# A change to a kernel

A Trainium2 kernel in Tile. Each change is traced through the code before it is run; then its result is given, and at the end why.

## The inputs

From the reference program:

~~~python
kernel_name = 'mk_conv_preact_d4_conv_nchw32_c1f305'
~~~

The reference program's inputs, by name, type and shape:

~~~text
x: float32 [8, 32, 256, 256]
L0_conv_w1r: float32 [32, 32, 32, 32]
L0_conv_w1i: float32 [32, 32, 32, 32]
L0_conv_w2r: float32 [32, 32, 32, 32]
L0_conv_w2i: float32 [32, 32, 32, 32]
L0_conv_bias: float32 [1, 32, 1, 1]
L1_conv_kernel: float32 [5, 5]
L2_conv_weight_ih: float32 [96, 96]
L2_conv_bias_ih: float32 [96]
L2_conv_weight_hh: float32 [96, 32]
L2_conv_bias_hh: float32 [96]
L3_conv_W: float32 [32, 160, 1, 1]
L3_conv_b: float32 [32]
~~~

## The kernel

This version passes the check below. Parts that the changes do not touch are left out, as marked.

~~~python
from contextlib import ExitStack
import numpy as np
import concourse.bass as bass
import concourse.tile as tile
from concourse import mybir
from concourse._compat import with_exitstack
F32 = mybir.dt.float32
AF = mybir.ActivationFunctionType
ALU = mybir.AluOpType
AX = mybir.AxisListType
PSUM = bass.MemoryType.PSUM
DRAM = bass.MemoryType.DRAM
P = 128
B, C, H, W = 8, 32, 256, 256
NG = 16
KM = 32
# ... lines 17 to 22 stand in the diff
    nc = tc.nc
    k = Consts()
    for name in ("fh", "fw", "gw", "eh", "ident", "ident32", "shift", "pair"):
        t = pool.tile(list(d[name].shape), F32, name=f"c_{name}")
        nc.sync.dma_start(out=t, in_=d[name])
        setattr(k, name, t)
    k.mean = pool.tile([P, P], F32, name="c_mean")
    nc.vector.memset(k.mean, 1.0 / P)
    k.mhalf = pool.tile([P, NG], F32, name="c_mhalf")
    nc.vector.memset(k.mhalf, -0.5)
    return k
def finish_stats(tc, pool, psum, k, mv, n, lhsT, tag, ptag="stat", pbufs=1):
    nc = tc.nc
    sq = pool.tile([P, n], F32, name=f"sq_{tag}", tag=f"sq_{tag}")
    nc.vector.tensor_tensor(sq, mv[:, :, 0], mv[:, :, 0], ALU.mult)
    nc.vector.tensor_tensor(mv[:, :, 1], mv[:, :, 1], sq, ALU.add)
    ps = psum.tile([P, n, 2], F32, name=f"stat_{tag}", tag=ptag, bufs=pbufs)
    nc.tensor.matmul(ps, lhsT=lhsT, rhs=mv, start=True, stop=True)
    st = pool.tile([P, n, 2], F32, name=f"st_{tag}", tag=f"st_{tag}")
    nc.vector.tensor_copy(st, ps)
    sq2 = pool.tile([P, n], F32, name=f"sq2_{tag}", tag=f"sq2_{tag}")
    nc.vector.tensor_tensor(sq2, st[:, :, 0], st[:, :, 0], ALU.mult)
    ve = pool.tile([P, n], F32, name=f"ve_{tag}", tag=f"ve_{tag}")
    nc.vector.tensor_tensor(ve, st[:, :, 1], sq2, ALU.subtract)
    nc.vector.tensor_scalar(ve, ve, 0.0, EPS, ALU.max, ALU.add)
    nc.gpsimd.tensor_tensor(st[:, :, 1], ve, k.mhalf[:, :n], ALU.pow)
    return st, ve
def forward_dft(tc, k, d, xfd):
    nc = tc.nc
    x = d["x"]
    CH = 8
    with ExitStack() as ctx:
        xp = ctx.enter_context(tc.tile_pool(name="a1x", bufs=4))
        wk = ctx.enter_context(tc.tile_pool(name="a1w", bufs=2))
        sm = ctx.enter_context(tc.tile_pool(name="a1s", bufs=3))
        ps = ctx.enter_context(tc.tile_pool(name="a1p", bufs=2, space=PSUM))
        ng = CH // 2
        units = [(b, c0) for b in range(B) for c0 in range(0, C, CH)]
        held = {}
        def prepare(u):
            b, c0 = units[u]
            xt = xp.tile([P, 2, CH, W], F32, name=f"xa_{u}", tag="xa")
            for ht in range(2):
                nc.sync.dma_start(
                    out=xt[:, ht],
                    in_=x[b, c0 : c0 + CH, ht * P : (ht + 1) * P, :].rearrange("c p w -> p c w"),
                )
            bs = sm.tile([P, ng, 2, 6], F32, name=f"bs_{u}", tag="bs")
            mv = sm.tile([P, ng, 2], F32, name=f"mv_{u}", tag="mv")
            for g in range(ng):
                for ht in range(2):
                    nc.vector.bn_stats(bs[:, g, ht, :], xt[:, ht, 2 * g : 2 * g + 2, :])
                nc.vector.bn_aggr(mv[:, g, :], bs[:, g])
            st, _ = finish_stats(tc, sm, ps, k, mv, ng, k.mean, "a1")
            for g in range(ng):
                nc.vector.tensor_scalar(
                    xt[:, :, 2 * g : 2 * g + 2, :],
                    xt[:, :, 2 * g : 2 * g + 2, :],
                    st[:, g, 0:1],
                    st[:, g, 1:2],
                    ALU.subtract,
                    ALU.mult,
                )
            held[u] = xt
        def transform(u, s2):
            c0, xt = units[u][1], held.pop(u)
            y = wk.tile([P, 2, 2, CH, KH], F32, name=f"y_{u}", tag="y")
            for q in range(2):
                for wt in range(2):
                    yp = ps.tile([P, 4, 2 * KH], F32, name=f"yp_{u}_{q}_{wt}", tag="yp", bufs=4)
                    for i in range(4):
                        for ht in range(2):
                            nc.tensor.matmul(
                                yp[:, i, :],
                                lhsT=xt[:, ht, 4 * q + i, wt * P : (wt + 1) * P],
                                rhs=k.fh[:, ht, :],
                                start=(ht == 0),
                                stop=(ht == 1),
                            )
                    nc.scalar.copy(
                        y[:, wt, :, 4 * q : 4 * q + 4, :],
                        yp.rearrange("p i (s k) -> p s i k", s=2),
                    )
            sp = ps.tile([P, CH, KH], F32, name=f"sp_{u}", tag="sp")
            for wt in range(2):
                for cs in range(2):
                    nc.tensor.matmul(
                        sp,
                        lhsT=k.fw[:, wt, cs, :],
                        rhs=y[:, wt, cs],
                        start=(wt == 0 and cs == 0),
                        stop=(wt == 1 and cs == 1),
# ... lines 115 to 117 left out
        for u, (b, c0) in enumerate(units):
            if u + 1 < len(units):
                prepare(u + 1)
            if c0 == 0:
                s2 = wk.tile([P, C, KH], F32, name=f"s2_{b}", tag="s2")
            transform(u, s2)
            if c0 + CH == C:
# ... lines 125 to 131 left out
def mix_modes(tc, d, xfd, smd):
    nc = tc.nc
    KC = 4
    HY = KM // 2
    with ExitStack() as ctx:
        wp = ctx.enter_context(tc.tile_pool(name="mw", bufs=3))
        one = ctx.enter_context(tc.tile_pool(name="m1", bufs=1))
        ps = ctx.enter_context(tc.tile_pool(name="mp", bufs=4, space=PSUM))
        xf = one.tile([P, 2, B, KM, KH], F32, name="xf")
        for s in range(2):
            for ri in range(2):
                p0 = 64 * s + 32 * ri
                for ro in range(2):
                    nc.sync.dma_start(out=xf[p0 : p0 + 32, ro], in_=xfd[s, ri ^ ro])
            p0 = 64 * s + 32
            nc.vector.tensor_scalar_mul(xf[p0 : p0 + 32, 0], xf[p0 : p0 + 32, 0], -1.0)
        sm = one.tile([P, 2 * B, HY, KM], F32, name="sm")
        ws = ((d["w1r"], d["w1i"]), (d["w2r"], d["w2i"]))
        n = 0
        for k0 in range(0, KM, KC):
            wt = wp.tile([P, C, KC * KM], F32, name=f"wt_{k0}", tag="wt")
            for s in range(2):
                for ri in range(2):
                    p0 = 64 * s + 32 * ri
                    nc.sync.dma_start(
                        out=wt[p0 : p0 + 32],
                        in_=ws[s][ri][:, :, k0 : k0 + KC, :].rearrange("i o x y -> i o (x y)"),
                    )
            for kp in range(0, KC, 2):
                for s in range(2):
                    r0 = 64 * s
                    mp = ps.tile([P, 2 * B, HY, 2], F32, name=f"mp_{k0}_{kp}_{s}", tag="mp")
                    for yh in range(2):
                        c0 = r0 + 32 * yh
                        for yl in range(HY):
                            ky = yh * HY + yl
                            for j in range(2):
                                kx = k0 + kp + j
                                nc.tensor.matmul(
                                    mp[c0 : c0 + 32, :, yl, j],
                                    lhsT=wt[r0 : r0 + 64, :, (kp + j) * KM + ky],
                                    rhs=xf[r0 : r0 + 64, :, :, ky, kx if s == 0 else KM - kx],
# ... lines 174 to 176 left out
                    dst = sm[r0 : r0 + 64, :, :, k0 + kp : k0 + kp + 2]
                    if n % 2:
                        nc.scalar.copy(dst, mp[r0 : r0 + 64])
                    else:
                        nc.vector.tensor_copy(dst, mp[r0 : r0 + 64])
                    n += 1
        for s in range(2):
            for yh in range(2):
                p0 = 64 * s + 32 * yh
                for ro in range(2):
                    nc.sync.dma_start(
                        out=smd[ro, yh, :, :, :, s, :].rearrange("b y o x -> o (b y) x"),
                        in_=sm[p0 : p0 + 32, ro * B : (ro + 1) * B].rearrange("o b y x -> o (b y) x"),
                    )
def inverse_and_conv(tc, k, d, smd, x2d, stb):
    nc = tc.nc
    x = d["x"]
    CH = 8
    HP = H + 4
    NX = 3
    with ExitStack() as ctx:
        one = ctx.enter_context(tc.tile_pool(name="a2c", bufs=1))
        xp = ctx.enter_context(tc.tile_pool(name="a2x", bufs=3))
        wk = ctx.enter_context(tc.tile_pool(name="a2w", bufs=3))
        sm = ctx.enter_context(tc.tile_pool(name="a2s", bufs=4))
        ps = ctx.enter_context(tc.tile_pool(name="a2p", bufs=2, space=PSUM))
        bias = one.tile([P, C], F32, name="bias0")
        nc.sync.dma_start(out=bias, in_=d["b0"].partition_broadcast(P))
        kb = one.tile([P, 25], F32, name="kb")
        nc.sync.dma_start(out=kb, in_=d["k1"].partition_broadcast(P))
        band = one.tile([P, 5, 192], F32, name="band")
        for dh in range(5):
            for j in range(5):
                kk = kb[:, 5 * dh + j : 5 * dh + j + 1]
                src = k.shift[:, j : j + 192]
                if j == 0:
                    nc.vector.tensor_scalar_mul(band[:, dh, :], src, kk)
                else:
                    nc.vector.scalar_tensor_tensor(band[:, dh, :], src, kk, band[:, dh, :], ALU.mult, ALU.add)
        xns = []
        for i in range(NX):
            t = one.tile([P, 2, 2, HP], F32, name=f"xn_{i}")
            nc.vector.memset(t, 0.0)
            xns.append(t)
        units = [(b, g) for b in range(B) for g in range(NG)]
        chunks, spectra, x1s = {}, {}, {}
        def load(b, c0):
            t = xp.tile([P, 2, CH, W], F32, name=f"xb_{b}_{c0}", tag="xb")
# ... lines 225 to 230 left out
            if c0 == 0:
                t = xp.tile([64, C, 2 * KM], F32, name=f"spec_{b}", tag="spec", bufs=2)
# ... lines 233 to 235 left out
                    )
                spectra[b] = t
        def first(u):
            b, g = units[u]
            c0 = 2 * g // CH * CH
            if (b, c0) not in chunks:
                load(b, c0)
            xt, spec = chunks[b, c0], spectra[b]
            tp = ps.tile([P, 2, W], F32, name=f"tp_{u}", tag="tp")
            for i in range(2):
                for r in range(2):
                    nc.tensor.matmul(
                        tp[64 * r : 64 * r + 64, i, :],
                        lhsT=spec[:, 2 * g + i, :],
                        rhs=k.gw[:, r, :],
                        start=True,
                        stop=True,
                    )
            tt = wk.tile([P, 2, W], F32, name=f"tt_{u}", tag="tt", bufs=2)
            nc.scalar.copy(tt, tp)
            x1 = wk.tile([P, 2, 2, H], F32, name=f"x1_{u}", tag="x1")
            bs = sm.tile([P, 2, 6], F32, name=f"bs1_{u}", tag="bs1")
            for wt in range(2):
                up = ps.tile([P, 2, H], F32, name=f"up_{u}_{wt}", tag="up")
                for i in range(2):
                    nc.tensor.matmul(
                        up[:, i, :], lhsT=tt[:, i, wt * P : (wt + 1) * P], rhs=k.eh, start=True, stop=False
                    )
                    for ht in range(2):
                        nc.tensor.matmul(
                            up[:, i, ht * P : (ht + 1) * P],
                            lhsT=xt[:, ht, (2 * g + i) % CH, wt * P : (wt + 1) * P],
                            rhs=k.ident,
                            start=False,
                            stop=(ht == 1),
                        )
                for i in range(2):
                    nc.scalar.activation(
                        x1[:, wt, i, :], up[:, i, :], AF.Identity, bias=bias[:, 2 * g + i : 2 * g + i + 1]
                    )
                nc.vector.bn_stats(bs[:, wt, :], x1[:, wt])
            mv = sm.tile([P, 1, 2], F32, name=f"mv1_{u}", tag="mv1")
            nc.vector.bn_aggr(mv[:, 0, :], bs)
            st, _ = finish_stats(tc, sm, ps, k, mv, 1, k.mean, "a2")
            nc.vector.tensor_scalar(
                xns[u % NX][:, :, :, 2 : 2 + H], x1, st[:, 0, 0:1], st[:, 0, 1:2], ALU.subtract, ALU.mult
            )
            x1s[u] = x1
        def second(u):
            b, g = units[u]
            xn, x1 = xns[u % NX], x1s.pop(u)
            vp = [ps.tile([P, 2, H], F32, name=f"vp_{u}_{wt}", tag="vp", bufs=3) for wt in range(2)]
            def own(wt, dh):
                nc.tensor.matmul(
                    vp[wt],
                    lhsT=band[:, dh, 32:160],
                    rhs=xn[:, wt, :, dh : dh + H],
                    start=(dh == 0),
                    stop=(dh == 4),
                )
            for wt in range(2):
                for dh in range(4):
                    own(wt, dh)
            for dh in range(5):
                nc.tensor.matmul(
                    vp[0][96:128],
                    lhsT=band[0:32, dh, 0:32],
                    rhs=xn[0:32, 1, :, dh : dh + H],
                    start=False,
                    stop=False,
                )
                nc.tensor.matmul(
                    vp[1][0:32],
                    lhsT=band[96:128, dh, 160:192],
                    rhs=xn[96:128, 0, :, dh : dh + H],
                    start=False,
                    stop=False,
                )
            for wt in range(2):
                own(wt, 4)
# ... lines 316 to 338 stand in the diff
        for u in range(n):
            if u + 1 < n:
                first(u + 1)
            stats[u] = second(u)
            if u >= 1:
                third(u - 1, stats.pop(u - 1))
        third(n - 1, stats.pop(n - 1))
def recurrence(tc, k, d, x2d, x3d, ckd, stb, mv3):
    nc = tc.nc
# ... lines 348 to 481 stand in the diff
        op = ctx.enter_context(tc.tile_pool(name="co", bufs=3))
        ps = ctx.enter_context(tc.tile_pool(name="cp", bufs=2, space=PSUM))
        w3 = one.tile([P, 5, C], F32, name="w3")
        b3 = one.tile([P, 1], F32, name="b3")
        for j in range(4):
# ... lines 487 to 504 stand in the diff
        for i in range(4):
            q = slice(32 * i, 32 * i + 32)
            nc.vector.tensor_copy(sel[q, :, i], shift[q])
        bp = ps.tile([P, 2, 4], F32, name="bp", tag="o0")
        nc.tensor.matmul(
            bp.rearrange("p b i -> p (b i)"),
            lhsT=wsum.rearrange("p j o -> p (j o)"),
            rhs=sel.rearrange("p b i -> p (b i)"),
            start=True,
            stop=True,
# ... lines 515 to 540 stand in the diff
        for bi in range(NB - 1, -1, -1):
            if bi > 0:
# ... lines 543 to 585 stand in the diff
                ot = op.tile([P, 4, 2 * H], F32, name=f"ot_{bi}_{b2}", tag="ot")
                for i in range(4):
                    nc.scalar.activation(ot[:, i], pts[i], AF.Identity, bias=bres[:, b2, i : i + 1])
                nc.scalar.dma_start(out=out[bi, b2], in_=ot)
@with_exitstack
def kernel_body(ctx: ExitStack, tc: tile.TileContext, d: dict, out: bass.AP):
# ... lines 592 to 604 stand in the diff
    recurrence(tc, k, d, x2d, x3d, ckd, stb, mv3)
    maxima_and_mix(tc, k, d, x3d, ckd, mv3, out)
def constants():
    n = np.arange(256)
    kh = np.arange(KH)
    ky = np.arange(KM)
    def angle(f, t):
        return 2.0 * np.pi * (np.outer(f, t) % 256) / 256.0
    a = angle(n, kh)
    fh = np.concatenate([np.cos(a), np.sin(a)], 1).reshape(2, P, 2 * KH).transpose(1, 0, 2)
    b = angle(n, ky)
    co, si = np.cos(b), np.sin(b)
    fw = np.stack([np.concatenate([co, -si, co, -si], 1), np.concatenate([-si, -co, si, co], 1)], 1)
    fw = fw.reshape(2, P, 2, P).transpose(1, 0, 2, 3)
    c = np.where(ky == 0, 1.0, 2.0)[:, None] / (H * W)
    co, si = np.cos(b).T * c, np.sin(b).T * c
    gw = np.concatenate([np.stack([co, si], 1), np.stack([-si, co], 1)], 0)
    f = np.concatenate([np.arange(KM), np.arange(-KM, 0)])
    e = angle(f, n)
    eh = np.concatenate([np.cos(e), -np.sin(e)], 0)
# ... lines 625 to 632 stand in the diff
    a = {name: np.asarray(v) for name, v in inputs.items()}
    laid = {
        "x": a["x"],
        "w1r": a["L0_conv_w1r"],
        "w1i": a["L0_conv_w1i"],
        "w2r": a["L0_conv_w2r"],
        "w2i": a["L0_conv_w2i"],
        "b0": a["L0_conv_bias"].reshape(C),
        "k1": a["L1_conv_kernel"].reshape(25),
        "wihT": a["L2_conv_weight_ih"].T,
        "bih": np.tile(a["L2_conv_bias_ih"].reshape(3, C).T, (4, 1)),
        "whhT": a["L2_conv_weight_hh"].T,
        "bhh": np.tile(a["L2_conv_bias_hh"].reshape(3, C).T, (4, 1)),
        "w3T": a["L3_conv_W"].reshape(C, 5 * C).T,
        "b3": a["L3_conv_b"],
    }
    return {name: np.ascontiguousarray(v) for name, v in laid.items()} | constants()
def kernel(**inputs):
    import concourse.bacc as _bacc
    from concourse.bass_utils import run_bass_kernel_spmd as _run
    nc = _bacc.Bacc("TRN2", target_bir_lowering=False, num_devices=1)
    arrays, d = {}, {}
    for name, a in arrays_of(inputs).items():
        arrays[f"in_{name}_dram"] = a
        d[name] = nc.dram_tensor(
            f"in_{name}_dram", a.shape, mybir.dt.from_np(a.dtype), kind="ExternalInput"
        ).ap()
    out = nc.dram_tensor("out_0_dram", (W // 8, 2, P, 4, 2 * H), F32, kind="ExternalOutput").ap()
# ... lines 661 to 665 stand in the diff
~~~

## The check

Each version is built for the chip and then run in the instruction-level simulator with its race detector on. The run must end, and the outputs must be finite and agree with the reference within bounds. A version can fail by a data race, a semaphore race, a deadlock, NaN or inf, wrong values, a read of memory that it has not written, or a refusal by the build. The simulator fills memory that was never written with NaN and refuses most reads of bytes that still belong to an earlier tile. Tile gives a tile its slot at its first write; tiles of one tag take their slots in the order in which the code first writes them, while other ready work may be reordered; a deadlock over slots is found when the kernel is built.

## Change 1, to the kernel above

~~~diff
--- before.py
+++ after.py
@@ -17,6 +17,8 @@
 KH = KM + 1
 EPS = 1e-5
 BIG = 3.0e38
+A = 4
+Q = H // A
 class Consts:
     pass
 def load_consts(tc, pool, d):
@@ -316,23 +318,31 @@
             x2 = wk.tile([P, 2, 2, H], F32, name=f"x2_{u}", tag="x2")
             bs = sm.tile([P, 2, 6], F32, name=f"bs2_{u}", tag="bs2")
             for wt in range(2):
-                nc.vector.tensor_tensor(x2[:, wt], vp[wt], x1[:, wt], ALU.add)
+                for i in range(2):
+                    nc.vector.tensor_tensor(
+                        x2[:, wt, i].rearrange("p (a q) -> p a q", a=A),
+                        vp[wt][:, i].rearrange("p (q a) -> p a q", a=A),
+                        x1[:, wt, i].rearrange("p (q a) -> p a q", a=A),
+                        ALU.add,
+                    )
                 nc.vector.bn_stats(bs[:, wt, :], x2[:, wt])
             for wt in range(2):
-                nc.gpsimd.dma_start(
-                    out=x2d[b, 2 * g : 2 * g + 2, wt * P : (wt + 1) * P, :].rearrange("c p h -> p c h"),
-                    in_=x2[:, wt],
-                )
+                for i in range(2):
+                    nc.sync.dma_start(
+                        out=x2d[b, :, 2 * g + i, wt * P : (wt + 1) * P, :].rearrange("a p q -> p a q"),
+                        in_=x2[:, wt, i].rearrange("p (a q) -> p a q", a=A),
+                    )
             return bs
         def third(u, bs):
             b, g = units[u]
             mv = sm.tile([P, 1, 2], F32, name=f"mv2_{u}", tag="mv2")
             nc.vector.bn_aggr(mv[:, 0, :], bs)
             st, _ = finish_stats(tc, sm, ps, k, mv, 1, k.mean, "a3")
-            col = (b % 4) * C + 2 * g
-            nc.vector.tensor_copy(
-                stb[:, b // 4, :, col : col + 2], st[:, 0, :].unsqueeze(2).to_broadcast([P, 2, 2])
-            )
+            for kind in range(2):
+                nc.vector.tensor_copy(
+                    stb[:, kind, b, :, 2 * g : 2 * g + 2],
+                    st[:, 0, kind : kind + 1].unsqueeze(2).to_broadcast([P, A, 2]),
+                )
         n = len(units)
         stats = {}
         first(0)
@@ -348,134 +358,184 @@
     WB = 8
     NB = W // WB
     NH = 4
+    NC = 2
+    BC = B // NC
     with ExitStack() as ctx:
         one = ctx.enter_context(tc.tile_pool(name="bc", bufs=1))
-        blk = ctx.enter_context(tc.tile_pool(name="bb", bufs=3))
+        blk = ctx.enter_context(tc.tile_pool(name="bb", bufs=2))
         wk = ctx.enter_context(tc.tile_pool(name="bw", bufs=2))
-        ps = ctx.enter_context(tc.tile_pool(name="bp", bufs=2, space=PSUM))
-        wih = one.tile([P, 3, 3, P], F32, name="wih")
-        whh = one.tile([P, 3, P], F32, name="whh")
-        nc.vector.memset(wih, 0.0)
-        nc.vector.memset(whh, 0.0)
-        for j in range(4):
-            q = slice(32 * j, 32 * j + 32)
-            for t in range(3):
-                nc.sync.dma_start(
-                    out=wih[q, t, :, q],
-                    in_=d["wihT"][32 * t : 32 * t + 32, :].rearrange("c (g o) -> c g o", g=3),
-                )
-            nc.sync.dma_start(out=whh[q, :, q], in_=d["whhT"].rearrange("c (g o) -> c g o", g=3))
+        ps = ctx.enter_context(tc.tile_pool(name="bp", bufs=1, space=PSUM))
+        def rows(i):
+            return slice(32 * i, 32 * i + 32)
+        wih = one.tile([P, 3, 3, C], F32, name="wih")
+        whh = one.tile([P, 3, C], F32, name="whh")
+        wmain = one.tile([P, 3, P], F32, name="wmain")
+        nc.vector.memset(wmain, 0.0)
+        for i in range(A):
+            nc.sync.dma_start(out=wih[rows(i)], in_=d["wihT"].rearrange("(t c) (g o) -> c t g o", t=3, g=3))
+            nc.sync.dma_start(out=whh[rows(i)], in_=d["whhT"].rearrange("c (g o) -> c g o", g=3))
+            for j in range(A):
+                if abs(i - j) < 2 and (i, j) not in ((1, 2), (2, 1)):
+                    t = i - j + 1
+                    nc.sync.dma_start(
+                        out=wmain[rows(i), :, rows(j)],
+                        in_=d["wihT"][32 * t : 32 * t + 32].rearrange("c (g o) -> c g o", g=3),
+                    )
         bih = one.tile([P, 3], F32, name="bih")
         bhh = one.tile([P, 3], F32, name="bhh")
         nc.sync.dma_start(out=bih, in_=d["bih"])
         nc.sync.dma_start(out=bhh, in_=d["bhh"])
         brz = one.tile([P, 2], F32, name="brz")
         nc.vector.tensor_tensor(brz, bih[:, 0:2], bhh[:, 0:2], ALU.add)
-        sc = one.tile([P, 2, 2], F32, name="sc2")
-        scp = ps.tile([P, 2, 2], F32, name="scp", tag="r")
-        for b2 in range(2):
-            for kind in range(2):
+        scp = ps.tile([P, 2, B], F32, name="scp", tag="r0")
+        for kind in range(2):
+            for b in range(B):
                 nc.tensor.matmul(
-                    scp[:, b2, kind : kind + 1],
-                    lhsT=stb[:, b2, kind, :],
+                    scp[:, kind, b : b + 1],
+                    lhsT=stb[:, kind, b].rearrange("p a c -> p (a c)"),
                     rhs=k.ident[:, 0:1],
                     start=True,
                     stop=True,
                 )
+        sc = one.tile([P, 2, B], F32, name="sc2")
         nc.vector.tensor_copy(sc, scp)
-        shift = one.tile([P, 2], F32, name="shift2")
-        nc.vector.scalar_tensor_tensor(shift, sc[:, :, 0], -1.0, sc[:, :, 1], ALU.mult, ALU.mult)
-        hs = [[one.tile([P, H + 2], F32, name=f"hs_{b2}_{i}") for i in range(NH)] for b2 in range(2)]
+        shift = one.tile([P, B], F32, name="shift2")
+        nc.vector.scalar_tensor_tensor(shift, sc[:, 0], -1.0, sc[:, 1], ALU.mult, ALU.mult)
+        hs = [[one.tile([P, BC, Q + 2], F32, name=f"hs_{x}_{i}") for i in range(NH)] for x in range(NC)]
         for t in hs[0] + hs[1]:
             nc.vector.memset(t, 0.0)
-        bst = one.tile([P, 2, W // 2, 6], F32, name="bst")
-        blocks = {}
+        bst = one.tile([P, B, NB, 6], F32, name="bst")
+        raws, norms, psums, owns = {}, {}, {}, {}
+        sem = tc.alloc_semaphore("own_parts")
         def load(bi):
-            got = []
-            for b2 in range(2):
-                t = blk.tile([P, WB, H], F32, name=f"xw_{bi}_{b2}", tag=f"xw{b2}")
-                nc.sync.dma_start(
-                    out=t,
-                    in_=x2d[4 * b2 : 4 * b2 + 4, :, bi * WB : (bi + 1) * WB, :].rearrange(
-                        "b c w h -> (b c) w h"
-                    ),
-                )
-                xn = blk.tile([P, WB, H], F32, name=f"xc_{bi}_{b2}", tag=f"xc{b2}", bufs=2)
-                nc.scalar.activation(
-                    xn, t, AF.Identity, bias=shift[:, b2 : b2 + 1], scale=sc[:, b2, 1:2]
-                )
-                got.append((t, xn))
-            blocks[bi] = got
-        def step(bi, wi, b2):
-            w = bi * WB + wi
-            raw, xn = blocks[bi][b2]
-            cur = xn[:, wi, :]
-            new = hs[b2][w % NH][:, 1 : 1 + H]
+            t = blk.tile([P, B, WB, Q], F32, name=f"xw_{bi}", tag="xw", bufs=4)
+            nc.sync.dma_start(
+                out=t.rearrange("p b w q -> p b (w q)"),
+                in_=x2d[:, :, :, bi * WB : (bi + 1) * WB, :].rearrange("b a c w q -> (a c) b (w q)"),
+            )
+            raws[bi] = t
+            norms[bi] = blk.tile([P, B, WB, Q], F32, name=f"xn_{bi}", tag="xn")
+        def normalise(bi, b):
+            nc.scalar.activation(
+                norms[bi][:, b], raws[bi][:, b], AF.Identity, bias=shift[:, b : b + 1], scale=sc[:, 1, b : b + 1]
+            )
+        def mm(out, i, j, lhsT, rhs, start, stop):
+            return nc.tensor.matmul(out[rows(j)], lhsT=lhsT, rhs=rhs[rows(i)], start=start, stop=stop)
+        R, Z, N = 0, 1, 2
+        GATES = ((R, "r"), (N, "ni"), (Z, "z"))
+        CROSS = ((0, 3, 0, 0), (2, 2, 1, 1), (0, 1, 2, 1), (2, 0, 3, 2))
+        def own(n, gate):
+            w, x = divmod(n, NC)
+            if w >= W:
+                return
+            key = ("r", "z", "nh")[gate]
+            out = psums[n, key] = ps.tile([P, BC, Q], F32, name=f"{key}_{n}", tag=f"{key}{x}")
+            cur = norms[w // WB][:, x * BC : (x + 1) * BC, w % WB, :]
+            for i in range(A):
+                owns[n] = mm(out, i, i, whh[rows(i), gate, :], cur, True, gate == N)
+        def main(n, prev):
+            for gate, key in GATES:
+                if gate == N:
+                    psums[n, key] = ps.tile([P, BC, Q], F32, name=f"ni_{n}", tag=f"ni{n % NC}")
+                nc.tensor.matmul(
+                    psums[n, key], lhsT=wmain[:, gate, :], rhs=prev[:, :, 1 : 1 + Q], start=gate == N, stop=False
+                )
+        def cross(n, prev):
+            for gate, key in GATES:
+                if gate == N:
+                    psums[n, key] = ps.tile([P, BC, Q], F32, name=f"ni_{n}", tag=f"ni{n % NC}")
+                nc.tensor.matmul(
+                    psums[n, key], lhsT=wmain[:, gate, :], rhs=prev[:, :, 1 : 1 + Q], start=gate == N, stop=False
+                )
+                for t, i, j, q0 in CROSS:
+                    ins = mm(psums[n, key], i, j, wih[rows(i), t, gate, :], prev[:, :, q0 : q0 + Q], False, True)
+                    if n in owns:
+                        owns.pop(n)
+                own(n + 1, gate)
+        def step(w, x):
+            bi, wi = w // WB, w % WB
+            bs = slice(x * BC, (x + 1) * BC)
+            raw, cur = raws[bi][:, bs, wi, :], norms[bi][:, bs, wi, :]
+            new = hs[x][w % NH][:, :, 1 : 1 + Q]
             if w == 0:
                 nc.vector.tensor_copy(new, cur)
             else:
-                prev = hs[b2][(w - 1) % NH]
-                rp = ps.tile([P, H], F32, name=f"r_{w}_{b2}", tag="r")
-                zp = ps.tile([P, H], F32, name=f"z_{w}_{b2}", tag="z")
-                ni = ps.tile([P, H], F32, name=f"ni_{w}_{b2}", tag="ni")
-                nh = ps.tile([P, H], F32, name=f"nh_{w}_{b2}", tag="nh")
-                nc.tensor.matmul(rp, lhsT=whh[:, 0, :], rhs=cur, start=True, stop=False)
-                nc.tensor.matmul(zp, lhsT=whh[:, 1, :], rhs=cur, start=True, stop=False)
-                nc.tensor.matmul(nh, lhsT=whh[:, 2, :], rhs=cur, start=True, stop=True)
-                for gate, out in ((0, rp), (2, ni), (1, zp)):
-                    for t in range(3):
-                        nc.tensor.matmul(
-                            out,
-                            lhsT=wih[:, t, gate, :],
-                            rhs=prev[:, t : t + H],
-                            start=(gate == 2 and t == 0),
-                            stop=(t == 2),
-                        )
-                r = wk.tile([P, H], F32, name=f"rs_{w}_{b2}", tag=f"rs{b2}")
-                z = wk.tile([P, H], F32, name=f"zs_{w}_{b2}", tag=f"zs{b2}")
-                n = wk.tile([P, H], F32, name=f"n_{w}_{b2}", tag=f"n{b2}")
-                nc.scalar.activation(r, rp, AF.Sigmoid, bias=brz[:, 0:1])
-                nc.vector.scalar_tensor_tensor(n, nh, bhh[:, 2:3], r, ALU.add, ALU.mult)
-                nc.vector.tensor_tensor(n, ni, n, ALU.add)
+                n, prev = NC * w + x, hs[x][(w - 1) % NH]
+                if n == NC:
+                    for gate in (R, N, Z):
+                        own(n, gate)
+                cross(n, prev)
+                p = {g: psums.pop((NC * w + x, g)) for g in ("r", "z", "ni", "nh")}
+                r = wk.tile([P, BC, Q], F32, name=f"rs_{w}_{x}", tag=f"rs{x}")
+                z = wk.tile([P, BC, Q], F32, name=f"zs_{w}_{x}", tag=f"zs{x}")
+                n = wk.tile([P, BC, Q], F32, name=f"n_{w}_{x}", tag=f"n{x}")
+                a = wk.tile([P, BC, Q], F32, name=f"a_{w}_{x}", tag=f"a{x}")
+                nc.scalar.activation(r, p["r"], AF.Sigmoid, bias=brz[:, 0:1])
+                nc.vector.scalar_tensor_tensor(n, p["nh"], bhh[:, 2:3], r, ALU.add, ALU.mult)
+                nc.vector.tensor_tensor(n, p["ni"], n, ALU.add)
+                nc.scalar.activation(z, p["z"], AF.Sigmoid, bias=brz[:, 1:2])
                 nc.scalar.activation(n, n, AF.Tanh, bias=bih[:, 2:3])
-                nc.scalar.activation(z, zp, AF.Sigmoid, bias=brz[:, 1:2])
-                nc.vector.tensor_tensor(n, n, cur, ALU.subtract)
+                nc.gpsimd.scalar_tensor_tensor(a, z, 1.0, cur, ALU.subtract, ALU.mult)
+                late()
                 nc.vector.tensor_tensor(n, n, z, ALU.mult)
-                nc.vector.tensor_tensor(new, n, cur, ALU.add)
-            nc.gpsimd.tensor_tensor(raw[:, wi, :], raw[:, wi, :], new, ALU.add)
-        carry = [None, None]
+                nc.vector.tensor_tensor(new, n, a, ALU.subtract)
+            nc.gpsimd.tensor_tensor(raw, raw, new, ALU.add)
+        pieces = []
+        def late():
+            if pieces:
+                pieces.pop(0)()
+        carry = [None]
+        def finish(bi):
+            raw = raws.pop(bi)
+            nc.sync.dma_start(
+                out=x3d[:, :, :, bi * WB : (bi + 1) * WB, :].rearrange("b a c w q -> (a c) b (w q)"),
+                in_=raw.rearrange("p b w q -> p b (w q)"),
+            )
+            for b in range(B):
+                pieces.append(
+                    lambda b=b: nc.vector.bn_stats(bst[:, b, bi, :], raw[:, b].rearrange("p w q -> p (w q)"))
+                )
+            if bi + 1 == NB:
+                return
+            m4 = wk.tile([P, B, 4, Q], F32, name=f"m4_{bi}", tag="m4", bufs=1)
+            m2 = wk.tile([P, B, 2, Q], F32, name=f"m2_{bi}", tag="m2", bufs=1)
+            cm = wk.tile([P, B, Q], F32, name=f"cm_{bi}", tag="cm", bufs=3)
+            for i in range(4):
+                s = slice(2 * i, 2 * i + 2)
+                pieces.append(
+                    lambda s=s: nc.vector.tensor_tensor(m4[:, s], raw[:, s, 0:4], raw[:, s, 4:8], ALU.max)
+                )
+            for i in range(2):
+                s = slice(4 * i, 4 * i + 4)
+                pieces.append(lambda s=s: nc.vector.tensor_tensor(m2[:, s], m4[:, s, 0:2], m4[:, s, 2:4], ALU.max))
+            pieces.append(lambda: nc.vector.tensor_tensor(cm, m2[:, :, 0], m2[:, :, 1], ALU.max))
+            def end():
+                if carry[0] is not None:
+                    nc.vector.tensor_tensor(cm, cm, carry[0], ALU.max)
+                carry[0] = cm
+                nc.sync.dma_start(out=ckd[bi + 1].rearrange("b a c q -> (a c) b q"), in_=cm)
+            pieces.append(end)
         load(0)
+        for b in range(B):
+            normalise(0, b)
         for bi in range(NB):
             if bi + 1 < NB:
                 load(bi + 1)
             for wi in range(WB):
-                for b2 in range(2):
-                    step(bi, wi, b2)
-            for b2 in range(2):
-                raw = blocks[bi][b2][0]
-                nc.sync.dma_start(
-                    out=x3d[4 * b2 : 4 * b2 + 4, :, bi * WB : (bi + 1) * WB, :].rearrange(
-                        "b c w h -> (b c) w h"
-                    ),
-                    in_=raw,
-                )
-                for j in range(WB // 2):
-                    nc.vector.bn_stats(bst[:, b2, bi * (WB // 2) + j, :], raw[:, 2 * j : 2 * j + 2, :])
-                if bi + 1 < NB:
-                    cm = wk.tile([P, H], F32, name=f"cm_{bi}_{b2}", tag=f"cm{b2}", bufs=3)
-                    nc.vector.tensor_reduce(cm, raw.rearrange("p w h -> p h w"), AX.X, ALU.max)
-                    if carry[b2] is not None:
-                        nc.vector.tensor_tensor(cm, cm, carry[b2], ALU.max)
-                    carry[b2] = cm
-                    nc.sync.dma_start(out=ckd[b2, bi + 1], in_=cm)
-            del blocks[bi]
-        for b2 in range(2):
-            nc.vector.bn_aggr(mv3[:, b2, :], bst[:, b2])
+                for x in range(NC):
+                    step(bi * WB + wi, x)
+                if bi + 1 < NB and wi < WB // 2:
+                    for b in (2 * wi, 2 * wi + 1):
+                        normalise(bi + 1, b)
+            finish(bi)
+        while pieces:
+            late()
+        for b in range(B):
+            nc.vector.bn_aggr(mv3[:, b, :], bst[:, b])
 def maxima_and_mix(tc, k, d, x3d, ckd, mv3, out):
     nc = tc.nc
     WB = 8
     NB = W // WB
-    NJ = 4
     with ExitStack() as ctx:
         one = ctx.enter_context(tc.tile_pool(name="cc", bufs=1))
         blk = ctx.enter_context(tc.tile_pool(name="cb", bufs=2))
@@ -487,18 +547,22 @@
             q = slice(32 * j, 32 * j + 32)
             nc.sync.dma_start(out=w3[q], in_=d["w3T"].rearrange("(t c) o -> c t o", t=5))
             nc.sync.dma_start(out=b3[q], in_=d["b3"].unsqueeze(1))
-        st, _ = finish_stats(tc, one, ps, k, mv3, 2, k.pair, "c", "o1", 2)
+        sta, _ = finish_stats(tc, one, ps, k, mv3, B, k.pair, "c", "o1", 2)
+        st = one.tile([P, 2, 2], F32, name="st3")
+        for i in range(4):
+            q = slice(32 * i, 32 * i + 32)
+            nc.vector.tensor_copy(st[q], sta[q, i::4, :])
         shift = one.tile([P, 2], F32, name="shift3")
         nc.vector.scalar_tensor_tensor(shift, st[:, :, 0], -1.0, st[:, :, 1], ALU.mult, ALU.mult)
         wsc = one.tile([P, 2, 5, C], F32, name="wsc")
         for b2 in range(2):
             nc.vector.tensor_scalar_mul(wsc[:, b2], w3, st[:, b2, 1:2])
             nc.vector.tensor_tensor(wsc[:, b2, 0], wsc[:, b2, 0], k.ident32, ALU.add)
-        wsum = one.tile([P, NJ, C], F32, name="wsum")
+        wsum = one.tile([P, A, C], F32, name="wsum")
         nc.vector.tensor_tensor(wsum[:, 0], w3[:, 0], w3[:, 1], ALU.add)
         for t in range(2, 5):
             nc.vector.tensor_tensor(wsum[:, 0], wsum[:, 0], w3[:, t], ALU.add)
-        for j in range(1, NJ):
+        for j in range(1, A):
             nc.vector.tensor_copy(wsum[:, j], wsum[:, 0])
         sel = one.tile([P, 2, 4], F32, name="sel")
         nc.vector.memset(sel, 0.0)
@@ -515,26 +579,33 @@
         )
         bres = one.tile([P, 2, 4], F32, name="bres")
         nc.vector.tensor_scalar_add(bres, bp, b3[:, 0:1])
-        cut = one.tile([P, 2, H], F32, name="cut")
-        nc.vector.memset(cut, BIG)
-        nc.vector.memset(cut[:, 0, 0:1], -BIG)
-        nc.vector.memset(cut[:, 1, H - 1 : H], -BIG)
-        cuts = one.tile([P, 2, WB, H], F32, name="cuts")
-        nc.vector.tensor_copy(cuts, cut.unsqueeze(2).to_broadcast([P, 2, WB, H]))
-        cutf = cuts.rearrange("p s w h -> p s (w h)")
+        QP = Q + 2
+        cuts = one.tile([P, 2, 2 * WB, QP], F32, name="cuts")
+        nc.vector.memset(cuts, BIG)
+        nc.vector.memset(cuts[:, 0, :, 0:1], -BIG)
+        nc.vector.memset(cuts[:, 1, :, QP - 1 : QP], -BIG)
+        cutf = cuts.rearrange("p s w q -> p s (w q)")
+        tops = [one.tile([P, 2, WB, QP], F32, name=f"top_{i}") for i in range(2)]
+        for t in tops:
+            nc.vector.memset(t, -BIG)
         xs, cks = {}, {}
         def load(bi):
-            xt = blk.tile([P, 2, WB, H], F32, name=f"x3_{bi}", tag="x3", bufs=3)
+            xt = blk.tile([P, 2, A, WB, Q], F32, name=f"x3_{bi}", tag="x3", bufs=2)
             w0 = bi * WB
             for b2 in range(2):
-                nc.sync.dma_start(
-                    out=xt[:, b2],
-                    in_=x3d[4 * b2 : 4 * b2 + 4, :, w0 : w0 + WB, :].rearrange("b c w h -> (b c) w h"),
-                )
+                for i in range(4):
+                    nc.sync.dma_start(
+                        out=xt[32 * i : 32 * i + 32, b2].rearrange("p a w q -> p a (w q)"),
+                        in_=x3d[4 * b2 + i, :, :, w0 : w0 + WB, :].rearrange("a c w q -> c a (w q)"),
+                    )
             xs[bi] = xt
             if bi > 0:
-                ck = blk.tile([P, 2, H], F32, name=f"ck_{bi}", tag="ck", bufs=3)
-                nc.sync.dma_start(out=ck, in_=ckd[:, bi].rearrange("b p h -> p b h"))
+                ck = blk.tile([P, 2, A, Q], F32, name=f"ck_{bi}", tag="ck", bufs=3)
+                for b2 in range(2):
+                    for i in range(4):
+                        nc.sync.dma_start(
+                            out=ck[32 * i : 32 * i + 32, b2], in_=ckd[bi, 4 * b2 + i].rearrange("a c q -> c a q")
+                        )
                 cks[bi] = ck
         after = None
         load(NB - 1)
@@ -543,43 +614,55 @@
                 load(bi - 1)
             xt = xs.pop(bi)
             ck = cks.pop(bi, None)
-            fwd = blk.tile([P, 2, WB, H], F32, name=f"fw_{bi}", tag="fw")
-            rev = blk.tile([P, 2, WB, H], F32, name=f"rv_{bi}", tag="rv")
+            fwd = blk.tile([P, 2, A, WB, Q], F32, name=f"fw_{bi}", tag="fw")
+            rev = blk.tile([P, 2, A, WB, Q], F32, name=f"rv_{bi}", tag="rv")
             if ck is not None:
-                nc.vector.tensor_tensor(fwd[:, :, 0, :], ck, xt[:, :, 0, :], ALU.max)
+                nc.vector.tensor_tensor(fwd[:, :, :, 0, :], ck, xt[:, :, :, 0, :], ALU.max)
             else:
-                nc.vector.tensor_copy(fwd[:, :, 0, :], xt[:, :, 0, :])
+                nc.vector.tensor_copy(fwd[:, :, :, 0, :], xt[:, :, :, 0, :])
             for w in range(1, WB):
-                nc.vector.tensor_tensor(fwd[:, :, w, :], fwd[:, :, w - 1, :], xt[:, :, w, :], ALU.max)
+                nc.vector.tensor_tensor(fwd[:, :, :, w, :], fwd[:, :, :, w - 1, :], xt[:, :, :, w, :], ALU.max)
             if after is not None:
-                nc.vector.tensor_tensor(rev[:, :, WB - 1, :], after, xt[:, :, WB - 1, :], ALU.max)
+                nc.vector.tensor_tensor(rev[:, :, :, WB - 1, :], after, xt[:, :, :, WB - 1, :], ALU.max)
             else:
-                nc.vector.tensor_copy(rev[:, :, WB - 1, :], xt[:, :, WB - 1, :])
+                nc.vector.tensor_copy(rev[:, :, :, WB - 1, :], xt[:, :, :, WB - 1, :])
             for w in range(WB - 2, -1, -1):
-                nc.vector.tensor_tensor(rev[:, :, w, :], rev[:, :, w + 1, :], xt[:, :, w, :], ALU.max)
-            after = rev[:, :, 0, :]
-            downs, ups = [], []
-            for b2 in range(2):
-                xf = xt[:, b2].rearrange("p w h -> p (w h)")
-                down = blk.tile([P, WB * H], F32, name=f"dn_{bi}_{b2}", tag="dn", bufs=2)
-                up = blk.tile([P, WB * H], F32, name=f"up_{bi}_{b2}", tag="up", bufs=2)
-                nc.vector.tensor_tensor_scan(down, cutf[:, 0, :], xf, -BIG, ALU.min, ALU.max)
-                nc.vector.tensor_tensor_scan(
-                    up[:, ::-1], cutf[:, 1, ::-1], xf[:, ::-1], -BIG, ALU.min, ALU.max
-                )
-                downs.append(down.rearrange("p (w h) -> p w h", w=WB))
-                ups.append(up.rearrange("p (w h) -> p w h", w=WB))
+                nc.vector.tensor_tensor(rev[:, :, :, w, :], rev[:, :, :, w + 1, :], xt[:, :, :, w, :], ALU.max)
+            after = rev[:, :, :, 0, :]
+            x = [xt[:, :, a] for a in range(A)]
+            down = blk.tile([P, 3, 2, WB, Q], F32, name=f"dn_{bi}", tag="dn", bufs=1)
+            up = blk.tile([P, 3, 2, WB, Q], F32, name=f"up_{bi}", tag="up", bufs=1)
+            top = tops[bi % 2]
+            dq = blk.tile([P, 2, WB, QP], F32, name=f"dq_{bi}", tag="dq", bufs=1)
+            uq = blk.tile([P, 2, WB, QP], F32, name=f"uq_{bi}", tag="uq", bufs=1)
+            tt = nc.vector.tensor_tensor
+            tt(down[:, 1], x[0], x[1], ALU.max)
+            tt(up[:, 1], x[2], x[3], ALU.max)
+            tt(top[:, :, :, 1 : 1 + Q], down[:, 1], up[:, 1], ALU.max)
+            df, uf, tf = (t.rearrange("p b w q -> p (b w q)") for t in (dq, uq, top))
+            nc.vector.tensor_tensor_scan(df, cutf[:, 0], tf, -BIG, ALU.min, ALU.max)
+            nc.vector.tensor_tensor_scan(uf[:, ::-1], cutf[:, 1, ::-1], tf[:, ::-1], -BIG, ALU.min, ALU.max)
+            before, after4 = dq[:, :, :, 0:Q], uq[:, :, :, 2 : 2 + Q]
+            tt(down[:, 0], before, x[0], ALU.max)
+            tt(down[:, 1], before, down[:, 1], ALU.max)
+            tt(down[:, 2], down[:, 1], x[2], ALU.max)
+            tt(up[:, 2], after4, x[3], ALU.max)
+            tt(up[:, 1], after4, up[:, 1], ALU.max)
+            tt(up[:, 0], up[:, 1], x[1], ALU.max)
+            downs = [down[:, 0], down[:, 1], down[:, 2], dq[:, :, :, 1 : 1 + Q]]
+            ups = [uq[:, :, :, 1 : 1 + Q], up[:, 0], up[:, 1], up[:, 2]]
             for b2 in range(2):
                 pts = [ps.tile([P, 2 * H], F32, name=f"o_{bi}_{b2}_{i}", tag=f"o{i}") for i in range(4)]
-                terms = ((0, xt[:, b2]), (3, fwd[:, b2]), (4, rev[:, b2]), (1, downs[b2]), (2, ups[b2]))
+                fws, rvs = [fwd[:, :, a] for a in range(A)], [rev[:, :, a] for a in range(A)]
+                terms = ((0, x), (3, fws), (4, rvs), (1, downs), (2, ups))
                 for n, (t, src) in enumerate(terms):
-                    for j in range(NJ):
+                    for j in range(A):
                         for i in range(4):
                             q = slice(32 * i, 32 * i + 32)
                             nc.tensor.matmul(
-                                pts[i][32 * j : 32 * j + 32, :],
+                                pts[i][32 * j : 32 * j + 32].rearrange("p (w q) -> p w q", q=Q),
                                 lhsT=wsc[q, b2, t, :],
-                                rhs=src[q, 2 * j : 2 * j + 2, :].rearrange("p w h -> p (w h)"),
+                                rhs=src[j][q, b2],
                                 start=(n == 0),
                                 stop=(n == 4),
                             )
@@ -592,13 +675,13 @@
     pool = ctx.enter_context(tc.tile_pool(name="const", bufs=1))
     dram = ctx.enter_context(tc.tile_pool(name="scratch", bufs=1, space=DRAM))
     k = load_consts(tc, pool, d)
-    stb = pool.tile([P, 2, 2, P], F32, name="stb")
-    mv3 = pool.tile([P, 2, 2], F32, name="mv3")
+    stb = pool.tile([P, 2, B, A, C], F32, name="stb")
+    mv3 = pool.tile([P, B, 2], F32, name="mv3")
     xfd = dram.tile([2, 2, C, B, KM, KH], F32, name="xfd")
     smd = dram.tile([2, 2, B, KM // 2, C, 2, KM], F32, name="smd")
-    x2d = dram.tile([B, C, W, H], F32, name="x2d")
-    x3d = dram.tile([B, C, W, H], F32, name="x3d")
-    ckd = dram.tile([2, W // 8, P, H], F32, name="ckd")
+    x2d = dram.tile([B, A, C, W, Q], F32, name="x2d")
+    x3d = dram.tile([B, A, C, W, Q], F32, name="x3d")
+    ckd = dram.tile([W // 8, B, A, C, Q], F32, name="ckd")
     forward_dft(tc, k, d, xfd)
     mix_modes(tc, d, xfd, smd)
     inverse_and_conv(tc, k, d, smd, x2d, stb)
@@ -625,8 +708,8 @@
     ident = np.eye(P)
     ident32 = np.tile(np.eye(C), (4, 1))
     shift = (np.arange(P)[:, None] == np.arange(196)[None, :] - 34).astype(np.float64)
-    i = np.arange(P) // 2
-    pair = 0.5 * (i[:, None] == i[None, :])
+    i = np.arange(P) % C // 2
+    pair = (i[:, None] == i[None, :]) / 8.0
     both = {"fh": fh, "fw": fw, "gw": gw, "eh": eh, "ident": ident, "ident32": ident32, "shift": shift, "pair": pair}
     return {name: np.ascontiguousarray(v, dtype=np.float32) for name, v in both.items()}
 def arrays_of(inputs):
@@ -661,5 +744,5 @@
     with tile.TileContext(nc) as tc:
         kernel_body(tc, d, out)
     r = _run(nc, [arrays], core_ids=[0])
-    y = r.results[0]["out_0_dram"].reshape(W // 8, 2, 4, C, 4, 2, H)
-    return np.ascontiguousarray(y.transpose(1, 4, 3, 6, 0, 2, 5)).reshape(B, C, H, W)
+    y = r.results[0]["out_0_dram"].reshape(W // 8, 2, A, C, 4, 8, Q)
+    return np.ascontiguousarray(y.transpose(1, 4, 3, 6, 2, 0, 5)).reshape(B, C, H, W)
~~~

### Trace

1. The diff, in order.
 - Constants: A=4, Q=64.
 - `second`: the vp+x1 add is split per channel, with h = 4q + a regrouped to (a q). Stores move to `nc.sync` and go to `x2d[b, :, 2 * g + i, ...]`.
 - `third`: `stb` is indexed [kind, b, a, c].
 - `recurrence`: new weights wih, whh and wmain; PSUM tags r/z/nh/ni × 2 with bufs=1; xw bufs=4, xn bufs=2; unused `sem`; `own`/`cross` matmuls; GpSimd blend; deferred `pieces`.
 - `maxima_and_mix`: statistics for 8 batches, residue-layout loads, scans over width 66, and new matmul views.
 - Scratch shapes, `pair` and the host reshape change.

2. The `second` arithmetic. `vp[wt][:, i]` is [128, 256]. Viewed as "p (q a) -> p a q" it is [128, 4, 64], and x1's view is the same. The output is x2 as (a q), also [128, 4, 64]. One operand is in PSUM and VectorE may read it. Every one of the 512 elements is written before `bn_stats` reads x2[:, wt]. This part closes.

3. The `second` store, at u=0: b=0, g=0, i=0, wt=0. `x2d` is [8, 4, 32, 256, 64]. `x2d[b, :, 2 * g + i, wt * P : (wt + 1) * P, :]` has shape [4, 128, 64]. The line then applies `.rearrange("a p q -> a p q")`, which permutes nothing, so `out` stays [4, 128, 64]. The source is `x2[:, wt, i].rearrange("p (a q) -> p a q", a=A)`, shape [128, 4, 64].
 Do the two sides name elements in one order? No. Both hold 32768 elements, but dim 0 is 4 on one side and 128 on the other.
 The removed store used "c p h -> p c h", giving [128, 2, 256] against x2[:, wt] of [128, 2, 256]. The first, middle and last u all show the same mismatch.

4. What follows from step 3? Either the builder compares shapes and stops, or it pairs elements in walking order.
 In walking order, source run (p=0, a=1) is run number 1. Destination run number 1 is (a=0, p=1). So residue 1 of column w=0 lands as residue 0 of column w=1. In general run 4p+a goes to destination a' = (4p+a)//128, p' = (4p+a)%128. Nothing later undoes this, since the recurrence load reads `x2d` as (a c) b (w q) with each field in its true meaning. The data would be finite and scrambled.
 The Trainium skill does not say whether the builder compares shapes. The printed transfers bear on it. `b3` is loaded with `.unsqueeze(1)` to meet a [32, 1] slice. The xw load reshapes its tile to "p b (w q)" to meet "(a c) b (w q)". The smd store reshapes both sides to o (b y) x. Every other printed pair has equal shapes, as a shape comparison in the transfer call would demand.

5. `third` and the scale matmuls. `stb[:, kind, b, :, 2g:2g+2]` is [128, 4, 2], and so is the broadcast source. lhsT "p a c -> p (a c)" is 128 columns and the output is [128, 1]. scp is 16 floats in tag r0, with independent columns and no accumulation. Closed.

6. Recurrence PSUM. There are eight tags with one bank each, which is exactly 8. At w=1, x=0, n=2: `own(2, R/N/Z)` runs, then cross(2) does the wmain matmul and four cross parts per gate, issuing own(3, gate) between gates. n=3 calls own(4), whose tags r0/z0/nh0 are released by step 2's reads, already traced. The last is n=511, where own(512) has w=256 and returns. No slot cycle appears.

7. Flags. own(2, R) has start=True on quadrants 0 to 3, each clearing only its own quadrant. wmain follows with start False and adds. For ni, wmain starts and covers all quadrants. CROSS sources 3→0 with q0=0, 2→1 and 1→2 with q0=1, and 0→3 with q0=2 give h−1 and h+1 correctly, and wmain omits exactly (1,2) and (2,1).

8. Row tiles. own writes quadrant i from row tile i, and cross writes quadrant j from row tile 3−j. Both use the same bank, and `sem` is never incremented or waited on. Could they collide? Between them in program order stands a 128-row wmain matmul into the same bank. The Trainium skill's TensorE page gives matmuls starting and completing in program order, while its PSUM page reports collisions between different row tiles in one bank and quadrant. Within one `for` of own or CROSS the quadrants are disjoint. A residual risk remains, but it is not certain.

9. The blend: a = (z−1)·cur and new = n·z − a, which equals n·z + (1−z)·cur. The GpSimd operands are all in SBUF. Whether `scalar_tensor_tensor` is built for that engine the skill does not say.

10. Pieces. finish(0) queues 8+4+2+1+1 = 16, and block 1 calls `late()` 16 times. m4, m2 and cm are written before they are read, and the last block drains in the while loop. norms for block bi+1 are written at wi 0..3, before own at wi=7 reads them.

11. Maxima. `sta[q, i::4, :]` picks batches i and i+4, and pair averages 4·2=8 partitions with 1/8. The tops borders are −BIG, and the cuts reset between rows of 66. Space: x3, fw and rv take 96 KiB, dn and up 24, ot 24, cuts and tops 16.5, dq and uq 8.25, ck 6, and constants, stb and small tiles about 19. That is near 194 KiB of 208. It fits.

12. Weighing. The mismatch of step 3 is on every schedule, and correct output is impossible with it. If the transfer call compares shapes, the first `second(0)` trace stops at build, before anything runs. If it only counts elements, the result is finite wrong values. The row-tile question of step 8 comes later and is only possible. The uniform matching of shapes elsewhere tips the forecast to a refusal at build, with wrong values close behind.

Verdict before the run: the build refuses it (chance of passing: 3 in 100).

### Result

The version was refused by the build.

~~~text
ValueError: I-17550: Engine Pool is invalid for TensorScalarPtr instruction. Must be DVE. A scalar_tensor_tensor runs only on the Vector engine (DVE), and the compiler refuses the program. Use nc.vector.scalar_tensor_tensor
  line 745, in kernel: kernel_body(tc, d, out)
  line 688, in kernel_body: recurrence(tc, k, d, x2d, x3d, ckd, stb, mv3)
  line 526, in recurrence: step(bi * WB + wi, x)
  line 478, in step: nc.gpsimd.scalar_tensor_tensor(a, z, 1.0, cur, ALU.subtract, ALU.mult)
~~~

## Trying a fix

The message rejects `nc.gpsimd.scalar_tensor_tensor(a, z, 1.0, cur, ALU.subtract, ALU.mult)`, line 478 in `step`: this form runs only on the Vector engine, DVE. Change 1 added the line, and step 9 left its legality open. It is first reached at w = 1, since w = 0 only copies. The repair can compute `(z - 1) * cur` on an engine that has the instruction. `nc.vector` does so in one instruction, ahead of the two Vector instructions that finish the blend; two GpSimd instructions would need more lines. No other printed GpSimd call uses this form: the others in this version are `tensor_tensor`. The call chain lies in `recurrence`, so the stores in `second` were built without the refusal that step 3 expected. Whether their values are right is not shown by this message.

~~~diff
--- before.py
+++ after.py
@@ -476,5 +476,5 @@
                 nc.scalar.activation(z, p["z"], AF.Sigmoid, bias=brz[:, 1:2])
                 nc.scalar.activation(n, n, AF.Tanh, bias=bih[:, 2:3])
-                nc.gpsimd.scalar_tensor_tensor(a, z, 1.0, cur, ALU.subtract, ALU.mult)
+                nc.vector.scalar_tensor_tensor(a, z, 1.0, cur, ALU.subtract, ALU.mult)
                 late()
                 nc.vector.tensor_tensor(n, n, z, ALU.mult)
~~~

The Vector form keeps operands and arithmetic, and all its tensors are in SBUF. No tile is added, so the space totals and the eight PSUM banks stay. What the refusal hid is the risk: the pairing of elements in the `x2d` store of step 3, which would give finite wrong values if it is as traced, then the mixed row tiles and the last phase's space. The store weighs most. Chance of passing: 60 in 100.

The patched version failed with a data race.

~~~text
PsumBankConflict: PSUM bank conflict (core 0): PE WRITE(r_2_17495) and the earlier PE WRITE(r_2_17495) both use PSUM bank 0, partitions 0-31, and nothing orders them: the earlier instruction is PE instruction #8113 and engine PE is only synchronized with PE instructions through #8112. PSUM collision: two Tensor Engine matmuls from different row tiles (stationary operands at SBUF partitions 0 and 96, tiling mode 32x32) write the same PSUM bank quadrant (partitions 0-31 and 0-31) without ordering. The PE array runs different row tiles of one tiling mode concurrently; on trn2 this is NRT error 1004 (PSUM_COLLISION) at 4 or more fp32 columns per matmul and silently wrong sums at 1-2 columns. Order the two with a semaphore wait, or put them on different banks. (neuron-cc's scheduler fences such pairs, in a pass concourse does not run; Tile serializes the accesses to each PSUM bank.)
[cut]
~~~

### A second try, on top of the first

The first fault is gone: the `a` blend builds, and a fault that it hid shows. Step 8 left this one open. For n = 2, `own(2, R)` writes `r_2` with i = 0: stationary rows 0-31, quadrant 0. After the `wmain` matmul, the first `CROSS` part (0, 3, 0, 0) writes the same quadrant from rows 96-127. That is row tiles 0 and 96 in one bank, and the race detector takes no completion order from the `wmain` matmul between; `sem` is never used. The same slip recurs in every quadrant, for r and z. The repair can order the pair, separate their banks, or remove one row tile. All eight banks are taken. A block-diagonal `whh`, used by one 128-row matmul as `wmain` is, leaves one 32-row tile per quadrant and the same sum.

~~~diff
--- before.py
+++ after.py
@@ -369,10 +369,11 @@
             return slice(32 * i, 32 * i + 32)
         wih = one.tile([P, 3, 3, C], F32, name="wih")
-        whh = one.tile([P, 3, C], F32, name="whh")
+        whh = one.tile([P, 3, P], F32, name="whh")
+        nc.vector.memset(whh, 0.0)
         wmain = one.tile([P, 3, P], F32, name="wmain")
         nc.vector.memset(wmain, 0.0)
         for i in range(A):
             nc.sync.dma_start(out=wih[rows(i)], in_=d["wihT"].rearrange("(t c) (g o) -> c t g o", t=3, g=3))
-            nc.sync.dma_start(out=whh[rows(i)], in_=d["whhT"].rearrange("c (g o) -> c g o", g=3))
+            nc.sync.dma_start(out=whh[rows(i), :, rows(i)], in_=d["whhT"].rearrange("c (g o) -> c g o", g=3))
             for j in range(A):
                 if abs(i - j) < 2 and (i, j) not in ((1, 2), (2, 1)):
@@ -432,6 +433,5 @@
             out = psums[n, key] = ps.tile([P, BC, Q], F32, name=f"{key}_{n}", tag=f"{key}{x}")
             cur = norms[w // WB][:, x * BC : (x + 1) * BC, w % WB, :]
-            for i in range(A):
-                owns[n] = mm(out, i, i, whh[rows(i), gate, :], cur, True, gate == N)
+            owns[n] = nc.tensor.matmul(out, lhsT=whh[:, gate, :], rhs=cur, start=True, stop=gate == N)
         def main(n, prev):
             for gate, key in GATES:
~~~

Every bank quadrant now gets 128-row matmuls and at most one 32-row tile, the pattern that `second` already uses for `vp` in the passing kernel. The flags hold: `own` starts all four quadrants of r, z and nh, and `wmain` starts ni. The wider `whh` adds 1152 bytes per partition, far from the limit. What remains is the comparison of values, above all the store of step 3, and the last phase, neither yet shown by a run. Chance of passing: 77 in 100.

The patched version passed the check.

The run confirms both repairs together: it builds, no bank conflict remains and the values agree; on a chip the patched version was not run. The patch cures the row-tile fault by removing one of the two row tiles. It gives up the blend on GpSimd and `own`'s four narrow matmuls with the compact `whh`. The first repair alone was run and was not enough; the second alone was not run. `sem` and `main` stay unused and could be removed.

## Why change 1 failed

The rule for the refusal comes from the build's message: this operation belongs to the Vector engine. Before the change the blend used `nc.vector.tensor_tensor`, and the printed `scalar_tensor_tensor` calls were all on `nc.vector`, so nothing broke the rule.

The runs showed a second fault. The Trainium skill's PSUM page gives its rule: two TensorE writes from different row tiles of one tiling mode must not be in flight together in one bank and quadrant. Tile adds nothing there beyond queue order. Before the change the gates of `recurrence` used 128-row matmuls alone, so no such pair existed. The block-diagonal `whh` keeps the sum, because its zero blocks add nothing across residues, and it makes `own` a 128-row matmul again.

On a chip. The build refuses this version, so no program exists and nothing reaches a chip.

The trace in hindsight. The right outcome was reached by a wrong cause. Step 12 decided on the store of step 3. Step 9 named the real operation and left its engine rule open.

Step 3's mismatch is false. The store's string in the diff is "a p q -> p a q", which step 3 misquoted; it brings the destination to [128, 4, 64], the order of the source. The patched version keeps that store unchanged and its values agree. Step 4's "finite and scrambled" and step 12's "correct output is impossible with it" fall too. The first try's doubt about these values is settled the same way.

The counts of steps 6, 10 and 11 hold on recount. Step 8's row-tile doubt was real: the run after the first patch met it between `own` and the first `CROSS` part, with the `wmain` matmul between them. Step 12 called it only possible and ranked it below the store.

To carry over. When a change moves an elementwise blend to another engine, check that the builder accepts that exact operation there: `tensor_tensor` being accepted on GpSimd says nothing for `scalar_tensor_tensor`. Quote a rearrange string letter by letter before deriving a shape from it. When matmuls are split into row tiles, list for each bank and quadrant the row tiles that write it; a full matmul between two of them is not to be taken as an order.
